# A change to a kernel

A Trainium2 kernel in raw Bass for eight cores. Each change is traced through the code before it is run; then its result is given, and at the end why.

## The inputs

From the reference program:

~~~python
kernel_name = 'mk_recurrent_d1_jaxref_4096_5c5c5e'
def setup_inputs(seed: int = 0):
    np.random.seed(seed)
    _w = jnp.asarray
    def _L0_attn_setup():
        import jax, jax.numpy as jnp
        import numpy as np
        BLOCK_H = 32
        BLOCK_W = 32
        N_FEAT = 4096
        K_FEAT = 4096
        key = jax.random.key(seed)
        k1, k2, k3 = jax.random.split(key, 3)
        data = jax.random.normal(k1, (4, 1024, K_FEAT), dtype=jnp.float32)
        weight = jax.random.normal(k2, (N_FEAT, K_FEAT), dtype=jnp.float32) * 0.02
        nb, kb = (N_FEAT // BLOCK_H, K_FEAT // BLOCK_W)
        block_pattern = jax.random.randint(k3, (nb, kb), 0, 2, dtype=jnp.int32)
        mask = jnp.repeat(jnp.repeat(block_pattern, BLOCK_H, axis=0), BLOCK_W, axis=1)
        return {'data': data, 'weight': weight, 'mask': mask}
    _L0_attn_in = _L0_attn_setup()
    def _L0_ffn_setup():
        import jax, jax.numpy as jnp
        import numpy as np
        HIDDEN = 4096
        INTER = 11008
        B, S = (2, 1024)
        key = jax.random.key(seed)
        ks = jax.random.split(key, 7)
        x = jax.random.normal(ks[0], (B, S, HIDDEN), dtype=jnp.float32)
        w_gate = jax.random.randint(ks[1], (INTER, HIDDEN), -127, 128, dtype=jnp.int32)
        w_up = jax.random.randint(ks[2], (INTER, HIDDEN), -127, 128, dtype=jnp.int32)
        w_down = jax.random.randint(ks[3], (HIDDEN, INTER), -127, 128, dtype=jnp.int32)
        s_gate = jax.random.uniform(ks[4], (INTER,), dtype=jnp.float32) * 0.02 + 0.001
        s_up = jax.random.uniform(ks[5], (INTER,), dtype=jnp.float32) * 0.02 + 0.001
        s_down = jax.random.uniform(ks[6], (HIDDEN,), dtype=jnp.float32) * 0.02 + 0.001
        return {'x': x, 'w_gate': w_gate, 's_gate': s_gate, 'w_up': w_up, 's_up': s_up, 'w_down': w_down, 's_down': s_down}
    _L0_ffn_in = _L0_ffn_setup()
    _d = {
        "L0_attn_data": _L0_attn_in["data"],
        "L0_attn_weight": _L0_attn_in["weight"],
        "L0_attn_mask": _L0_attn_in["mask"],
        "L0_ffn_w_gate": _L0_ffn_in["w_gate"],
        "L0_ffn_s_gate": _L0_ffn_in["s_gate"],
        "L0_ffn_w_up": _L0_ffn_in["w_up"],
        "L0_ffn_s_up": _L0_ffn_in["s_up"],
        "L0_ffn_w_down": _L0_ffn_in["w_down"],
        "L0_ffn_s_down": _L0_ffn_in["s_down"],
    }
    _x0 = _d["L0_attn_data"]
    _d["L0_attn_data"] = jax.random.normal(jax.random.fold_in(jax.random.key(seed), 1), (4, 2048, 4096), dtype=_x0.dtype)
    del _x0
    return _d
~~~

## The kernel

This version passes the check below.

~~~python
import numpy as np
import ml_dtypes
from contextlib import ExitStack
import concourse.bass as bass
import concourse.mybir as mybir
from concourse.bass_utils import run_bass_kernel_spmd
F32 = mybir.dt.float32
F16 = mybir.dt.float16
BF16 = mybir.dt.bfloat16
I32 = mybir.dt.int32
AF = mybir.ActivationFunctionType
ALU = mybir.AluOpType
AX = mybir.AxisListType
NCORES = 8
T = 1024
D = 4096
NI = 11008
NPR = 43
EPS = 1e-5
NA, NC = 2 * NPR, 16
UC, UD = NA, NA + NC
KCH = (15, 14, 14)
KOF = (0, 15, 29)
NU = UD + 48
BANK = (0, 1, 2, 0, 1, 2, 3)
SPROD = (0, 1, 2, 5, 6)
SIN = ((0, 1, 1), (2, 3, 1), (2, 1, 1), (3, 1, -1), (0, 2, -1))
TTS = (0, 4, 1, 5, 2, 6, 3, 7)
def kind(n):
    if n < UC:
        return "u" if n % 2 else "g"
    return "c" if n < UD else "d"
def npass(n):
    return (n - UD) // 16
def nks(n):
    return KCH[npass(n)] if n >= UD else 16
def build_nc():
    nc = bass.Bass("TRN2", target_bir_lowering=False)
    din = lambda n, s, d: nc.dram_tensor(n, s, d, kind="ExternalInput").ap()
    d_x = din("x", [T, D], F32)
    d_xT = din("xT", [16, 128, 2048], F32)
    d_hwt = din("hwt", [16, 4, 128, 2048], F32)
    d_mask = din("mask", [D, D], I32)
    d_hwg = din("hwg", [NPR, 4, 128, 2048], I32)
    d_hwu = din("hwu", [NPR, 4, 128, 2048], I32)
    d_hwd = [din(f"hwd{c}", [16, 4, 128, KCH[c] * 128], I32) for c in range(3)]
    d_sg = din("sgc", [128, NA], F32)
    d_su = din("suc", [128, NA], F32)
    d_sd = din("sdc", [128, 32], F32)
    d_e32 = din("e32f", [128, D], BF16)
    d_gm4 = din("gmat4", [128, 4], F32)
    d_idn = din("identh", [128, 128], F16)
    d_out = nc.dram_tensor("outT", [16, 128, 2048], F32, kind="ExternalOutput").ap()
    d_h = nc.dram_tensor("hcd", [7, 128, NPR * 512], BF16, kind="Internal").ap()
    d_s = nc.dram_tensor("sTd", [16, 128, 2048], BF16, kind="Internal").ap()
    d_pt = nc.dram_tensor("ptd", [16, 128, 2048], F32, kind="Internal").ap()
    with ExitStack() as top:
        sem = lambda n: top.enter_context(nc.semaphore(n))
        sems = lambda n, k: [sem(f"{n}{i}") for i in range(k)]
        cst_ld = sems("cst_ld", 5)
        x_ld = sems("x_ld", 6)
        sqv, rst, agg, nrm_a, nrm_p = sem("sqv"), sem("rst"), sem("agg"), sem("nrm_a"), sem("nrm_p")
        bns, rcp = sem("bns"), sem("rcp")
        ptr, xcp, xcmb = sem("ptr"), sem("xcp"), sem("xcmb")
        w_ld = sems("w_ld", 8)
        s_ok, prod, cp = sem("s_ok"), sem("prod"), sem("cp")
        q1, r1, q2, r2 = sem("q1"), sem("r1"), sem("q2"), sem("r2")
        t11, o11, t22, o22 = sem("t11"), sem("o11"), sem("t22"), sem("o22")
        sil_ok, hs, cmb, hc_st = sem("sil_ok"), sem("hs"), sem("cmb"), sem("hc_st")
        mk_ld = sems("mk_ld", 2)
        mred, mmm, mth, mex, mcp, e32_ld = (sem("mred"), sem("mmm"), sem("mth"), sem("mex"),
                                            sem("mcp"), sem("e32_ld"))
        wt_ld = sems("wt_ld", 3)
        wm, cc, s_st = sem("wm"), sem("cc"), sem("s_st")
        hx_ld = sems("hx_ld", 7)
        dcp, d21, d12 = sem("dcp"), sem("d21"), sem("d12")
        o_st = sems("o_st", 2)
        pt_ld, st_ld, xt_ld = sem("pt_ld"), sem("st_ld"), sem("xt_ld")
        gsl, fmul, fadd = sem("gsl"), sem("fmul"), sem("fadd")
        base = (nc.sbuf_base + 63) // 64 * 64
        at = lambda n, s, d, o: nc.alloc_sbuf_tensor_at(n, s, d, offset=base + o)
        K = 1024
        X = [at(f"X{i}", [128, 8192], F16, 16 * K * i) for i in range(7)]
        H = [at(f"H{i}", [128, 8192], BF16, 16 * K * i) for i in range(7)]
        f0 = 112 * K
        raw = [at(f"raw{i}", [128, 2048], BF16, f0 + 4 * K * i) for i in range(4)]
        f0 += 16 * K
        sg_c = at("sg_c", [128, NA], F32, f0)
        su_c = at("su_c", [128, NA], F32, f0 + 352)
        sd_c = at("sd_c", [128, 32], F32, f0 + 704)
        gm4 = at("gm4", [128, 4], F32, f0 + 832)
        idn = at("idn", [128, 128], F16, f0 + 864)
        bmf = at("bmf", [128, 128], BF16, f0 + 1120)
        red = [at(f"red{i}", [128, 128], F32, f0 + 1376 + 512 * i) for i in range(2)]
        bst = [at(f"bst{i}", [128, 48], F32, f0 + 2400 + 192 * i) for i in range(2)]
        mv = at("mv", [128, 16], F32, f0 + 2784)
        sqt = at("sqt", [128, 8], F32, f0 + 2848)
        rstd = at("rstd", [128, 8], F32, f0 + 2880)
        nmr = at("nmr", [128, 8], F32, f0 + 2912)
        epsc = at("epsc", [128, 1], F32, f0 + 2944)
        u0 = f0 + 3 * K
        xs = [at(f"xs{i}", [128, D], F32, u0 + o * K) for i, o in enumerate((16, 32, 0))]
        xn = [at(f"xn{i}", [128, D], F16, u0 + (48 + 8 * i) * K) for i in range(2)]
        tm12 = at("tm12", [128, 2048], F16, u0 + 64 * K)
        tm21 = at("tm21", [128, 2048], F16, u0 + 68 * K)
        S = [at(f"S{i}", [128, 2048], BF16, u0 + 4 * K * i) for i in range(4)]
        raw += [at(f"raw{4 + i}", [128, 2048], BF16, u0 + (16 + 4 * i) * K) for i in range(4)]
        m2, m5, m1 = [at(n, [128, 512], F32, u0 + o * K) for n, o in (("m2", 32), ("m5", 34), ("m1", 36))]
        C11 = at("C11", [128, 512], F32, u0 + 38 * K)
        C22 = at("C22", [128, 512], F32, u0 + 40 * K)
        st = at("st", [128, 2048], BF16, u0 + 38 * K)
        mk = [at(f"mk{i}", [128, 1024], I32, u0 + (42 + 4 * i) * K) for i in range(2)]
        e32 = at("e32", [128, D], BF16, u0 + 42 * K)
        me = at("me", [128, 4096], BF16, u0 + 50 * K)
        sil = at("sil", [128, 2048], F32, u0 + 58 * K)
        hc = at("hc", [128, 7 * 512], BF16, u0 + 66 * K)
        hb = at("hb", [128, 1024], BF16, u0 + 73 * K)
        wts = [at(f"wts{i}", [128, 2048], F32, u0 + o * K) for i, o in enumerate((42, 58, 66))]
        ot = [at(f"ot{i}", [128, 2048], F32, u0 + o * K) for i, o in enumerate((42, 58))]
        pt = at("pt", [128, 2048], F32, u0 + 50 * K)
        xt = at("xt", [128, 2048], F32, u0 + 66 * K)
        bk = [nc.alloc_psum_tensor(f"bk{i}", [128, 512], F32) for i in range(8)]
        trb = [b.bitcast(F16) for b in bk]
        def bank(n, s):
            return bk[(4 * n + s) % 7]
        def slot(n, b):
            return (4 * n + b) % 8
        def w_cnt(n, b):
            return 16 * sum(1 for m in range(n % 2, n + 1, 2) if kind(m) != "c")
        def x4(t, j):
            return t[:, :].rearrange("p (k t) -> p k t", t=512)[:, :, j * 128:(j + 1) * 128]
        def k16(t):
            return t[:, :].rearrange("p (k t) -> p k t", t=128)
        WT_SLOT = [0] * 4 + [(i + 1) % 3 for i in range(60)]
        WT_USE = [sum(1 for j in range(i + 1) if WT_SLOT[j] == WT_SLOT[i]) for i in range(64)]
        WT_PREV = [max([j for j in range(i) if WT_SLOT[j] == WT_SLOT[i]], default=None) for i in range(64)]
        with nc.Block("all") as blk:
            @blk.sync
            def _(sy):
                def xload(tt):
                    for h in range(2):
                        if tt >= 3:
                            sy.wait_ge(nrm_p if h else nrm_a, tt - 2)
                        sy.dma_start(xs[tt % 3][:, h * 2048:(h + 1) * 2048],
                                     d_x[TTS[tt] * 128:(TTS[tt] + 1) * 128, h * 2048:(h + 1) * 2048]
                                     ).then_inc(x_ld[2 * (tt % 3) + h], 16)
                xload(0)
                for i, (t, d) in enumerate([(idn, d_idn), (sg_c, d_sg), (su_c, d_su), (sd_c, d_sd),
                                            (gm4, d_gm4)]):
                    sy.dma_start(t[:, :], d).then_inc(cst_ld[i], 16)
                for tt in range(1, 8):
                    xload(tt)
                sy.wait_ge(nrm_a, 8)
                sy.wait_ge(nrm_p, 8)
                sy.wait_ge(ptr, 32)
                for c in range(128):
                    if c >= 2:
                        sy.wait_ge(mred, c - 1)
                    sy.dma_start(mk[c % 2][:, :],
                                 d_mask[(c // 4) * 128:(c // 4 + 1) * 128, (c % 4) * 1024:(c % 4 + 1) * 1024]
                                 ).then_inc(mk_ld[c % 2], 16)
                sy.wait_ge(mred, 128)
                sy.dma_start(e32[:, :], d_e32).then_inc(e32_ld, 16)
                for i in range(64):
                    if i == 0:
                        sy.wait_ge(mex, 8)
                    elif WT_PREV[i] is not None:
                        sy.wait_ge(wm, WT_PREV[i] + 1)
                    else:
                        sy.wait_ge(hs, 4 * NPR)
                        sy.wait_ge(cmb, 5 * NPR)
                        sy.wait_ge(hc_st, 16 * NPR)
                    sy.dma_start(wts[WT_SLOT[i]][:, :], d_hwt[i // 4, i % 4]
                                 ).then_inc(wt_ld[WT_SLOT[i]], 16)
                sy.wait_ge(hc_st, 16 * NPR)
                def hload(c, i):
                    sy.wait_ge(prod, 7 * (UD + 16 * c - 1) + i + 1)
                    sy.dma_start(H[i][:, 0:KCH[c] * 512],
                                 d_h[i, :, KOF[c] * 512:(KOF[c] + KCH[c]) * 512]).then_inc(hx_ld[i], 16)
                def pload(n):
                    v = (n - UD) % 16
                    first = n == UD + 16
                    if first:
                        sy.wait_ge(wm, 64)
                    else:
                        sy.wait_ge(d12, n - UD - 16)
                        sy.wait_ge(r2, n - UD - 16)
                    p = n - 16
                    sy.wait_ge(o_st[p % 2], 16 * ((p - UD) // 2 + 1))
                    sy.dma_start(pt[:, :], d_pt[v]).then_inc(pt_ld, 16)
                def sxload(n):
                    v = (n - UD) % 16
                    if n == UD + 32:
                        sy.wait_ge(s_st, 16 * 16)
                        sy.wait_ge(wm, 64)
                    else:
                        sy.wait_ge(fadd, 2 * (n - UD - 32))
                    sy.dma_start(st[:, :], d_s[v]).then_inc(st_ld, 16)
                    sy.dma_start(xt[:, :], d_xT[v]).then_inc(xt_ld, 16)
                for i in range(7):
                    hload(0, i)
                for c in (1, 2):
                    for i in range(5):
                        hload(c, i)
                    pload(UD + 16 * c)
                    for i in (5, 6):
                        hload(c, i)
                    for v in range(16):
                        if c == 2:
                            sxload(UD + 32 + v)
                        if v < 15:
                            pload(UD + 16 * c + v + 1)
                for i in range(2):
                    sy.wait_ge(o_st[i], 16 * 24)
            @blk.gpsimd
            def _(gp):
                def wload(n):
                    for b in range(4):
                        if n in (0, 1):
                            if n == 1:
                                gp.wait_ge(nrm_a, 7)
                                gp.wait_ge(nrm_p, 7)
                        else:
                            m = n - 2
                            gp.wait_ge(s_ok, 5 * m + (5, 4, 5, 4)[b])
                            if b in (1, 2):
                                gp.wait_ge(prod, 7 * m + (0, 4, 5)[b])
                        k = nks(n) * 128
                        if kind(n) == "d":
                            src = d_hwd[npass(n)][(n - UD) % 16, b]
                        else:
                            src = (d_hwg if kind(n) == "g" else d_hwu)[n // 2, b]
                        gp.dma_start(raw[slot(n, b)][:, 0:k], src).then_inc(w_ld[slot(n, b)], 16)
                for tt in range(8):
                    gp.wait_ge(rcp, tt + 1)
                    gp.wait_ge(x_ld[2 * (tt % 3) + 1], 16 * (tt // 3 + 1))
                    if tt >= 2:
                        gp.wait_ge(ptr, 4 * (tt - 2) + 4)
                    gp.tensor_scalar(xn[tt % 2][:, 2048:], xs[tt % 3][:, 2048:], mv[:, 2 * tt:2 * tt + 1],
                                     rstd[:, tt:tt + 1], ALU.subtract, ALU.mult).then_inc(nrm_p, 1)
                    if tt == 5:
                        wload(0)
                for n in range(1, NU):
                    if kind(n) != "c":
                        wload(n)
            @blk.tensor
            def _(te):
                te.wait_ge(cst_ld[0], 16)
                for tt in range(8):
                    for k in range(4):
                        te.wait_ge(nrm_p if k >= 2 else nrm_a, tt + 1)
                        if tt >= 2:
                            te.wait_ge(xcp, 4 * (tt - 2) + k + 1)
                        for c in range(8):
                            ins = te.transpose(trb[4 * (tt % 2) + k][:, c * 128:(c + 1) * 128],
                                               xn[tt % 2][:, (8 * k + c) * 128:(8 * k + c + 1) * 128],
                                               idn[:, :])
                        ins.then_inc(ptr, 1)
                te.wait_ge(cst_ld[4], 16)
                for n in range(NU):
                    kd = kind(n)
                    nk = nks(n)
                    for i in range(7):
                        if i in SPROD:
                            o = 5 * n + SPROD.index(i)
                            te.wait_ge(s_ok, o + 1)
                            A = S[o % 4]
                        else:
                            b = 1 if i == 3 else 2
                            if kd == "c":
                                te.wait_ge(wm, 4 * (n - UC) + b + 1)
                            else:
                                te.wait_ge(w_ld[slot(n, b)], w_cnt(n, b))
                            A = raw[slot(n, b)]
                        if n == 0:
                            if i < 2:
                                te.wait_ge(xcp, (26, 32)[i])
                            else:
                                te.wait_ge(xcmb, 15 + (0, 0, 2, 1, 3, 5, 4)[i])
                        if kd == "d" and (n - UD) % 16 == 0:
                            te.wait_ge(hx_ld[i], 16 * (npass(n) + 1))
                        B = H[i] if kd == "d" else X[i]
                        s = BANK[i]
                        if i in (0, 1, 2, 6):
                            e = 4 * n + s - 7
                            if e >= 0:
                                te.wait_ge(o22 if e % 4 in (1, 3) else o11, e // 4 + 1)
                        else:
                            te.wait_ge(cp, 3 * n + i - 2)
                        for k in range(nk):
                            ins = te.matmul(bank(n, s)[:, :], A[:, k * 128:(k + 1) * 128],
                                            B[:, k * 512:(k + 1) * 512],
                                            start=(k == 0 and i in (0, 1, 2, 6)), stop=(k == nk - 1),
                                            skip_group_check=True)
                        ins.then_inc(prod, 1)
                        if i == 0 and n < 2 * 40:
                            pr = n // 2
                            if kd == "u" and pr < 32:
                                te.wait_ge(mred, 4 * pr + 4)
                                if pr >= 1:
                                    te.wait_ge(mth, pr)
                                te.matmul(bk[7][:, 0:4], red[pr % 2][:, :], gm4[:, :],
                                          start=True, stop=True).then_inc(mmm, 1)
                            if kd == "g" and pr >= 32:
                                e = pr - 32
                                te.wait_ge(e32_ld, 16)
                                te.wait_ge(mth, 32)
                                if e >= 1:
                                    te.wait_ge(mcp, e)
                                for k in range(4):
                                    kt = 4 * e + k
                                    ins = te.matmul(bk[7][:, k * 128:(k + 1) * 128],
                                                    e32[:, kt * 128:(kt + 1) * 128], bmf[:, :],
                                                    start=True, stop=True, skip_group_check=True)
                                ins.then_inc(mex, 1)
            @blk.scalar
            def _(sc):
                def copies(tt):
                    jp, th = tt // 2, tt % 2
                    j = TTS[tt] % 4
                    for k in range(4):
                        sc.wait_ge(ptr, 4 * tt + k + 1)
                        if th == 0:
                            dst = x4(X[0], j)[:, 8 * k:8 * k + 8, :] if k < 2 else k16(tm21)[:, 8 * k - 16:8 * k - 8, :]
                        else:
                            dst = k16(tm12)[:, 8 * k:8 * k + 8, :] if k < 2 else x4(X[1], j)[:, 8 * k - 16:8 * k - 8, :]
                        if jp >= 1 and (th == 0) == (k >= 2):
                            sc.wait_ge(xcmb, 5 * jp)
                        sc.activation(dst, trb[4 * th + k][:, :].rearrange("p (k t) -> p k t", t=128),
                                      AF.Copy).then_inc(xcp, 1)
                for tt in range(8):
                    sc.wait_ge(agg, tt + 1)
                    sc.activation(sqt[:, tt:tt + 1], mv[:, 2 * tt + 1:2 * tt + 2], AF.Sqrt,
                                  bias=epsc[:, 0:1]).then_inc(sqv, 1)
                    sc.wait_ge(rst, tt + 1)
                    sc.wait_ge(x_ld[2 * (tt % 3)], 16 * (tt // 3 + 1))
                    if tt >= 2:
                        sc.wait_ge(ptr, 4 * (tt - 2) + 2)
                    sc.activation(xn[tt % 2][:, 0:2048], xs[tt % 3][:, 0:2048], AF.Identity,
                                  bias=nmr[:, tt:tt + 1], scale=rstd[:, tt:tt + 1]).then_inc(nrm_a, 1)
                    if tt >= 1:
                        copies(tt - 1)
                copies(7)
                sc.wait_ge(xcmb, 20)
                for n in range(NU):
                    kd = kind(n)
                    v = (n - UD) % 16
                    ps = npass(n) if kd == "d" else -1
                    sc.wait_ge(prod, 7 * n + 1)
                    if n >= 1:
                        sc.wait_ge(o11, n)
                    sc.activation(m2[:, :], bank(n, 0)[:, :], AF.Copy).then_inc(cp, 1)
                    if kd in "gc" and n >= 2 and n <= UC:
                        pr = n // 2 - 1
                        sc.wait_ge(cmb, 5 * pr + 5)
                        sc.dma_start(d_h[:, :, pr * 512:(pr + 1) * 512].rearrange("i p t -> p i t"),
                                     hc[:, :].rearrange("p (i t) -> p i t", i=7)).then_inc(hc_st, 16)
                    if n > UC and n <= UD:
                        sc.wait_ge(cc, 2 * (n - UC))
                        sc.wait_ge(o22, n)
                        sc.dma_start(d_s[n - 1 - UC], st[:, :]).then_inc(s_st, 16)
                    if n > UD and n <= UD + 32:
                        sc.wait_ge(o22, n)
                        if n <= UD + 16:
                            sc.wait_ge(dcp, 2 * (n - UD))
                        sc.dma_start(d_pt[(n - 1 - UD) % 16], ot[(n - 1) % 2][:, :]
                                     ).then_inc(o_st[(n - 1) % 2], 16)
                    sc.wait_ge(prod, 7 * n + 2)
                    sc.activation(m5[:, :], bank(n, 1)[:, :], AF.Copy).then_inc(cp, 1)
                    sc.wait_ge(prod, 7 * n + 3)
                    if n >= 1:
                        sc.wait_ge(o22, n)
                    sc.activation(m1[:, :], bank(n, 2)[:, :], AF.Copy).then_inc(cp, 1)
                    if kd == "g":
                        pr = n // 2
                        col = sg_c[:, 2 * pr:2 * pr + 1], sg_c[:, 2 * pr + 1:2 * pr + 2]
                        if 32 <= pr < 40:
                            e = pr - 32
                            sc.wait_ge(mex, e + 1)
                            sc.activation(
                                me[:, :].rearrange("p (n k b) -> p k n b", n=32, k=32)[:, 4 * e:4 * e + 4],
                                bk[7][:, :].rearrange("p (k n b) -> p k n b", k=4, n=32),
                                AF.Copy).then_inc(mcp, 1)
                        if n == 0:
                            sc.wait_ge(cst_ld[1], 16)
                        sc.wait_ge(prod, 7 * n + 4)
                        if pr >= 1:
                            sc.wait_ge(hs, 4 * pr)
                        sc.activation(sil[:, 1024:1536], bank(n, 0)[:, :], AF.Silu, scale=col[1]
                                      ).then_inc(sil_ok, 1)
                        sc.wait_ge(prod, 7 * n + 5)
                        sc.activation(sil[:, 512:1024], bank(n, 1)[:, :], AF.Silu, scale=col[0]
                                      ).then_inc(sil_ok, 1)
                        sc.wait_ge(o11, n + 1)
                        sc.activation(sil[:, 0:512], C11[:, :], AF.Silu, scale=col[0]).then_inc(sil_ok, 1)
                        sc.wait_ge(o22, n + 1)
                        sc.activation(sil[:, 1536:2048], C22[:, :], AF.Silu, scale=col[1]).then_inc(sil_ok, 1)
                    if kd == "c":
                        sc.wait_ge(prod, 7 * n + 4)
                        if n > UC:
                            sc.wait_ge(s_st, 16 * (n - UC))
                        else:
                            sc.wait_ge(hs, 4 * NPR)
                        sc.activation(st[:, 1024:1536], bank(n, 0)[:, :], AF.Copy).then_inc(cc, 1)
                        sc.wait_ge(prod, 7 * n + 5)
                        sc.activation(st[:, 512:1024], bank(n, 1)[:, :], AF.Copy).then_inc(cc, 1)
                    if ps == 0:
                        sc.wait_ge(prod, 7 * n + 4)
                        if n >= UD + 2:
                            sc.wait_ge(o_st[n % 2], 16 * ((n - UD) // 2))
                        else:
                            sc.wait_ge(wm, 64)
                        sc.activation(ot[n % 2][:, 1024:1536], bank(n, 0)[:, :], AF.Copy).then_inc(dcp, 1)
                        sc.wait_ge(prod, 7 * n + 5)
                        sc.activation(ot[n % 2][:, 512:1024], bank(n, 1)[:, :], AF.Copy).then_inc(dcp, 1)
                    if ps == 2:
                        col = sd_c[:, 2 * v:2 * v + 1], sd_c[:, 2 * v + 1:2 * v + 2]
                        o = ot[n % 2]
                        sc.wait_ge(d21, n - UD - 15)
                        sc.activation(o[:, 1024:1536], o[:, 1024:1536], AF.Silu, scale=col[1]).then_inc(gsl, 1)
                        sc.wait_ge(d12, n - UD - 15)
                        sc.activation(o[:, 512:1024], o[:, 512:1024], AF.Silu, scale=col[0]).then_inc(gsl, 1)
                        sc.wait_ge(o11, n + 1)
                        sc.activation(o[:, 0:512], o[:, 0:512], AF.Silu, scale=col[0]).then_inc(gsl, 1)
                        if v >= 1:
                            sc.wait_ge(fadd, 2 * v)
                            sc.dma_start(d_out[v - 1], ot[(n - 1) % 2][:, :]).then_inc(o_st[(n - 1) % 2], 16)
                        sc.wait_ge(o22, n + 1)
                        sc.activation(o[:, 1536:2048], o[:, 1536:2048], AF.Silu, scale=col[1]).then_inc(gsl, 1)
                sc.wait_ge(fadd, 32)
                sc.dma_start(d_out[15], ot[(NU - 1) % 2][:, :]).then_inc(o_st[(NU - 1) % 2], 16)
            @blk.vector
            def _(ve):
                ve.memset(epsc[:, :], EPS).then_inc(bns, 1)
                def stats(tt):
                    for g in range(8):
                        if g % 4 == 0:
                            ve.wait_ge(x_ld[2 * (tt % 3) + g // 4], 16 * (tt // 3 + 1))
                        ve.bn_stats(bst[tt % 2][:, 6 * g:6 * g + 6],
                                    xs[tt % 3][:, g * 512:(g + 1) * 512]).then_inc(bns, 1)
                    ve.wait_ge(bns, 1 + 8 * (tt + 1))
                    ve.bn_aggr(mv[:, 2 * tt:2 * tt + 2], bst[tt % 2][:, :]).then_inc(agg, 1)
                def rs(tt):
                    ve.wait_ge(sqv, tt + 1)
                    ve.reciprocal(rstd[:, tt:tt + 1], sqt[:, tt:tt + 1]).then_inc(rcp, 1)
                    ve.wait_ge(rcp, tt + 1)
                    ve.scalar_tensor_tensor(nmr[:, tt:tt + 1], mv[:, 2 * tt:2 * tt + 1], -1.0,
                                            rstd[:, tt:tt + 1], ALU.mult, ALU.mult).then_inc(rst, 1)
                def xcombos(tt):
                    j = TTS[tt] % 4
                    ve.wait_ge(xcp, 4 * tt + 4)
                    if tt % 2 == 0:
                        ve.tensor_tensor(x4(X[3], j), k16(tm21), x4(X[0], j), ALU.subtract).then_inc(xcmb, 1)
                    else:
                        ve.tensor_tensor(x4(X[2], j), x4(X[0], j), x4(X[1], j), ALU.add).then_inc(xcmb, 1)
                        ve.tensor_tensor(x4(X[4], j), k16(tm12), x4(X[1], j), ALU.subtract).then_inc(xcmb, 1)
                        ve.tensor_tensor(x4(X[6], j), x4(X[0], j), k16(tm12), ALU.add).then_inc(xcmb, 1)
                        ve.tensor_tensor(x4(X[5], j), k16(tm21), x4(X[1], j), ALU.add).then_inc(xcmb, 1)
                for tt in range(8):
                    stats(tt)
                    if tt >= 2:
                        xcombos(tt - 2)
                    rs(tt)
                xcombos(6)
                xcombos(7)
                def ssum(n, j):
                    if n >= NU:
                        return
                    b0, b1, sg = SIN[j]
                    for b in (b0, b1):
                        if kind(n) == "c":
                            ve.wait_ge(wm, 4 * (n - UC) + b + 1)
                        else:
                            ve.wait_ge(w_ld[slot(n, b)], w_cnt(n, b))
                    o = 5 * n + j
                    if o >= 4:
                        ve.wait_ge(prod, 7 * ((o - 4) // 5) + SPROD[(o - 4) % 5] + 1)
                    else:
                        ve.wait_ge(nrm_a, 8)
                        ve.wait_ge(nrm_p, 8)
                    k = nks(n) * 128
                    ve.tensor_tensor(S[o % 4][:, 0:k], raw[slot(n, b0)][:, 0:k], raw[slot(n, b1)][:, 0:k],
                                     ALU.add if sg > 0 else ALU.subtract).then_inc(s_ok, 1)
                def maskw(n, b):
                    i = 4 * (n - UC) + b
                    ve.wait_ge(wt_ld[WT_SLOT[i]], 16 * WT_USE[i])
                    ve.wait_ge(mcp, 8)
                    m = n - 2
                    ve.wait_ge(s_ok, 5 * m + (5, 4, 5, 4)[b])
                    if b in (1, 2):
                        ve.wait_ge(prod, 7 * m + (0, 4, 5)[b])
                    nt = 2 * (n - UC) + (1, 1, 0, 0)[b]
                    half = (0, 1, 0, 1)[b]
                    mb = bass.AP(me.ap().tensor, nt * 128 + half * 64, [[4096, 128], [1, 64], [0, 32]])
                    ve.tensor_tensor(raw[slot(n, b)][:, :].rearrange("p (a c) -> p a c", c=32),
                                     wts[WT_SLOT[i]][:, :].rearrange("p (a c) -> p a c", c=32),
                                     mb, ALU.mult).then_inc(wm, 1)
                def mreduce(c):
                    ve.wait_ge(mk_ld[c % 2], 16 * (c // 2 + 1))
                    if c >= 8:
                        ve.wait_ge(mmm, c // 4 - 1)
                    ve.tensor_reduce(red[(c // 4) % 2][:, (c % 4) * 32:(c % 4 + 1) * 32],
                                     mk[c % 2][:, :].rearrange("p (s e) -> p s e", e=32),
                                     AX.X, ALU.add).then_inc(mred, 1)
                def fin_mul(n):
                    o = ot[n % 2]
                    w = n - UD - 32
                    ve.wait_ge(gsl, 4 * w + 4)
                    ve.wait_ge(st_ld, 16 * (w + 1))
                    for h in range(2):
                        ve.tensor_tensor(o[:, h * 1024:(h + 1) * 1024], o[:, h * 1024:(h + 1) * 1024],
                                         st[:, h * 1024:(h + 1) * 1024], ALU.mult).then_inc(fmul, 1)
                def fin_add(n):
                    o = ot[n % 2]
                    w = n - UD - 32
                    ve.wait_ge(xt_ld, 16 * (w + 1))
                    for h in range(2):
                        ve.wait_ge(fmul, 2 * w + h + 1)
                        ve.tensor_tensor(o[:, h * 1024:(h + 1) * 1024], o[:, h * 1024:(h + 1) * 1024],
                                         xt[:, h * 1024:(h + 1) * 1024], ALU.add).then_inc(fadd, 1)
                for j in range(4):
                    ssum(0, j)
                for n in range(NU):
                    kd = kind(n)
                    pr = n // 2
                    ps = npass(n) if kd == "d" else -1
                    nxc = UC <= n + 1 < UD
                    o = ot[n % 2]
                    ssum(n, 4)
                    if nxc and n >= UC:
                        maskw(n + 1, 0)
                    if n == UC - 1:
                        maskw(UC, 2)
                    if nxc and n >= UC:
                        maskw(n + 1, 1)
                    ssum(n + 1, 0)
                    ve.wait_ge(cp, 3 * n + 2)
                    ve.tensor_tensor(m2[:, :], m2[:, :], m5[:, :], ALU.add).then_inc(q1, 1)
                    if nxc and n >= UC:
                        maskw(n + 1, 2)
                    if nxc:
                        maskw(n + 1, 3)
                    ssum(n + 1, 1)
                    ve.wait_ge(cp, 3 * n + 3)
                    ve.wait_ge(q1, n + 1)
                    ve.tensor_tensor(m1[:, :], m1[:, :], m2[:, :], ALU.subtract).then_inc(r1, 1)
                    if ps >= 1:
                        w = n - UD - 15
                        ve.wait_ge(pt_ld, 16 * w)
                        ve.wait_ge(r1, n + 1)
                        ve.tensor_tensor(m2[:, :], m2[:, :], pt[:, 0:512], ALU.subtract).then_inc(q2, 1)
                        ve.tensor_tensor(m1[:, :], m1[:, :], pt[:, 1536:2048], ALU.add).then_inc(r2, 1)
                    if kd == "g" and pr < 32:
                        mreduce(4 * pr)
                        mreduce(4 * pr + 1)
                    if kd == "u":
                        if pr < 32:
                            ve.wait_ge(mmm, pr + 1)
                            ve.tensor_scalar(bmf[:, 4 * pr:4 * pr + 4], bk[7][:, 0:4], 0.0, None,
                                             ALU.is_gt).then_inc(mth, 1)
                        if n == 1:
                            ve.wait_ge(cst_ld[2], 16)
                        ve.wait_ge(prod, 7 * n + 4)
                        ve.wait_ge(sil_ok, 4 * pr + 1)
                        if pr >= 1:
                            ve.wait_ge(cmb, 5 * pr)
                        ve.scalar_tensor_tensor(hb[:, 0:512], bank(n, 0)[:, :], su_c[:, 2 * pr + 1:2 * pr + 2],
                                                sil[:, 1024:1536], ALU.mult, ALU.mult).then_inc(hs, 1)
                    if ps >= 1:
                        ve.wait_ge(prod, 7 * n + 4)
                        ve.wait_ge(o_st[n % 2], 16 * ((n - UD) // 2))
                        ve.tensor_tensor(o[:, 1024:1536], bank(n, 0)[:, :], pt[:, 1024:1536],
                                         ALU.add).then_inc(d21, 1)
                    if ps == 2 and n > UD + 32:
                        fin_mul(n - 1)
                    if n == UC - 2:
                        maskw(UC, 0)
                    if kd == "g" and pr < 32:
                        mreduce(4 * pr + 2)
                        mreduce(4 * pr + 3)
                    if kd == "u":
                        ve.wait_ge(prod, 7 * n + 5)
                        ve.wait_ge(sil_ok, 4 * pr + 2)
                        ve.scalar_tensor_tensor(hb[:, 512:1024], bank(n, 1)[:, :], su_c[:, 2 * pr:2 * pr + 1],
                                                sil[:, 512:1024], ALU.mult, ALU.mult).then_inc(hs, 1)
                    if ps >= 1:
                        ve.wait_ge(prod, 7 * n + 5)
                        ve.tensor_tensor(o[:, 512:1024], bank(n, 1)[:, :], pt[:, 512:1024],
                                         ALU.add).then_inc(d12, 1)
                    if ps == 2 and n > UD + 32:
                        fin_add(n - 1)
                    ve.wait_ge(prod, 7 * n + 6)
                    ve.wait_ge(q1, n + 1)
                    if ps >= 1:
                        ve.wait_ge(q2, n - UD - 15)
                    ve.tensor_tensor(m2[:, :], bank(n, 2)[:, :], m2[:, :], ALU.subtract).then_inc(t11, 1)
                    if kd == "g":
                        ve.wait_ge(sil_ok, 4 * pr + 2)
                        dst = C11[:, :]
                    if kd == "u":
                        ve.wait_ge(sil_ok, 4 * pr + 4)
                        dst = C11[:, :]
                    if kd == "c":
                        ve.wait_ge(cc, 2 * (n - UC) + 2)
                        dst = st[:, 0:512]
                    if kd == "d":
                        if ps == 0:
                            ve.wait_ge(dcp, 2 * (n - UD) + 2)
                        dst = o[:, 0:512]
                    ve.wait_ge(t11, n + 1)
                    ve.tensor_tensor(dst, m2[:, :], bank(n, 0)[:, :], ALU.add).then_inc(o11, 1)
                    ssum(n + 1, 2)
                    if kd == "u":
                        ve.wait_ge(o11, n + 1)
                        if pr >= 1:
                            ve.wait_ge(hc_st, 16 * pr)
                        ve.scalar_tensor_tensor(hc[:, 0:512], C11[:, :], su_c[:, 2 * pr:2 * pr + 1],
                                                sil[:, 0:512], ALU.mult, ALU.mult).then_inc(hs, 1)
                        ve.wait_ge(hs, 4 * pr + 3)
                        ve.tensor_tensor(hc[:, 3072:3584], hc[:, 0:512], hb[:, 512:1024],
                                         ALU.add).then_inc(cmb, 1)
                        ve.tensor_tensor(hc[:, 1536:2048], hb[:, 0:512], hc[:, 0:512],
                                         ALU.subtract).then_inc(cmb, 1)
                    if n == UC - 2:
                        maskw(UC, 1)
                    ve.wait_ge(prod, 7 * n + 7)
                    ve.wait_ge(r1, n + 1)
                    if ps >= 1:
                        ve.wait_ge(r2, n - UD - 15)
                    ve.tensor_tensor(m1[:, :], bank(n, 3)[:, :], m1[:, :], ALU.add).then_inc(t22, 1)
                    dst = {"g": C22[:, :], "u": C22[:, :], "c": st[:, 1536:2048], "d": o[:, 1536:2048]}[kd]
                    ve.wait_ge(t22, n + 1)
                    ve.tensor_tensor(dst, m1[:, :], bank(n, 1)[:, :], ALU.add).then_inc(o22, 1)
                    ssum(n + 1, 3)
                    if kd == "u":
                        ve.wait_ge(o22, n + 1)
                        ve.scalar_tensor_tensor(hc[:, 512:1024], C22[:, :], su_c[:, 2 * pr + 1:2 * pr + 2],
                                                sil[:, 1536:2048], ALU.mult, ALU.mult).then_inc(hs, 1)
                        ve.wait_ge(hs, 4 * pr + 4)
                        ve.tensor_tensor(hc[:, 1024:1536], hc[:, 0:512], hc[:, 512:1024],
                                         ALU.add).then_inc(cmb, 1)
                        ve.tensor_tensor(hc[:, 2048:2560], hb[:, 512:1024], hc[:, 512:1024],
                                         ALU.subtract).then_inc(cmb, 1)
                        ve.tensor_tensor(hc[:, 2560:3072], hb[:, 0:512], hc[:, 512:1024],
                                         ALU.add).then_inc(cmb, 1)
                fin_mul(NU - 1)
                fin_add(NU - 1)
    nc.finalize()
    return nc
_NC_CACHE = None
def kernel(L0_attn_data, L0_attn_weight, L0_attn_mask, L0_ffn_w_gate, L0_ffn_s_gate,
           L0_ffn_w_up, L0_ffn_s_up, L0_ffn_w_down, L0_ffn_s_down):
    global _NC_CACHE
    asc = np.ascontiguousarray
    x2 = np.asarray(L0_attn_data, dtype=np.float32).reshape(NCORES * T, D)
    w = np.asarray(L0_attn_weight, dtype=np.float32)
    mask = asc(np.asarray(L0_attn_mask, dtype=np.int32))
    wg = np.asarray(L0_ffn_w_gate, dtype=np.int32)
    wu = np.asarray(L0_ffn_w_up, dtype=np.int32)
    wd = np.asarray(L0_ffn_w_down, dtype=np.int32)
    sg = np.asarray(L0_ffn_s_gate, dtype=np.float32)
    su = np.asarray(L0_ffn_s_up, dtype=np.float32)
    sd = np.asarray(L0_ffn_s_down, dtype=np.float32)
    def blocks(a):
        n = a.shape[0] // 256
        b = a.reshape(n, 2, 128, 2, 16, 128).transpose(0, 1, 3, 5, 4, 2)
        return asc(np.stack([b[:, 1, 0], b[:, 1, 1], b[:, 0, 0], b[:, 0, 1]], 1).reshape(n, 4, 128, 2048))
    wdr = wd.reshape(16, 2, 128, NPR, 2, 128)
    def dblocks(c):
        b = wdr[:, :, :, KOF[c]:KOF[c] + KCH[c]].transpose(0, 1, 4, 5, 3, 2)
        return asc(np.stack([b[:, 1, 0], b[:, 1, 1], b[:, 0, 0], b[:, 0, 1]], 1).reshape(16, 4, 128, KCH[c] * 128))
    c = np.arange(D)
    p = np.arange(128)[:, None]
    shared = dict(hwt=blocks(w), mask=mask, hwg=blocks(wg), hwu=blocks(wu),
                  hwd0=dblocks(0), hwd1=dblocks(1), hwd2=dblocks(2),
                  sgc=asc(sg.reshape(NA, 128).T), suc=asc(su.reshape(NA, 128).T),
                  sdc=asc(sd.reshape(32, 128).T),
                  e32f=(c // 32 == p).astype(ml_dtypes.bfloat16),
                  gmat4=(np.arange(4) == p // 32).astype(np.float32),
                  identh=np.eye(128, dtype=np.float16))
    in_maps = []
    for ci in range(NCORES):
        xc = asc(x2[ci * T:(ci + 1) * T])
        xT = asc(xc.T.reshape(16, 2, 128, 1024).transpose(0, 2, 1, 3).reshape(16, 128, 2048))
        in_maps.append(dict(x=xc, xT=xT, **shared))
    if _NC_CACHE is None:
        _NC_CACHE = build_nc()
    res = run_bass_kernel_spmd(_NC_CACHE, in_maps, core_ids=list(range(NCORES)))
    out = np.concatenate([np.asarray(r["outT"]).reshape(16, 128, 2, 1024).transpose(0, 2, 1, 3).reshape(D, T).T
                          for r in res.results], axis=0)
    return asc(out.reshape(4, 2048, D).astype(np.float32))
~~~

## The check

Each version is built for the chip and then run in the instruction-level simulator with its race detector on. The run must end, and the outputs must be finite and agree with the reference within bounds. A version can fail by a data race, a semaphore race, a deadlock, NaN or inf, wrong values, a read of memory that it has not written, or a refusal by the build. The simulator fills memory that was never written with NaN and refuses most reads of bytes that still belong to an earlier tile.

## Change 1, to the kernel above

~~~diff
--- before.py
+++ after.py
@@ -57,9 +57,9 @@
     with ExitStack() as top:
         sem = lambda n: top.enter_context(nc.semaphore(n))
         sems = lambda n, k: [sem(f"{n}{i}") for i in range(k)]
-        cst_ld = sems("cst_ld", 5)
+        cst_ld = sems("cst_ld", 6)
         x_ld = sems("x_ld", 6)
-        sqv, rst, agg, nrm_a, nrm_p = sem("sqv"), sem("rst"), sem("agg"), sem("nrm_a"), sem("nrm_p")
+        rst, agg, nrm_a, nrm_p = sem("rst"), sem("agg"), sem("nrm_a"), sem("nrm_p")
         bns, rcp = sem("bns"), sem("rcp")
         ptr, xcp, xcmb = sem("ptr"), sem("xcp"), sem("xcmb")
         w_ld = sems("w_ld", 8)
@@ -94,10 +94,9 @@
         red = [at(f"red{i}", [128, 128], F32, f0 + 1376 + 512 * i) for i in range(2)]
         bst = [at(f"bst{i}", [128, 48], F32, f0 + 2400 + 192 * i) for i in range(2)]
         mv = at("mv", [128, 16], F32, f0 + 2784)
-        sqt = at("sqt", [128, 8], F32, f0 + 2848)
+        mhalf = at("mhalf", [128, 1], F32, f0 + 2944)
         rstd = at("rstd", [128, 8], F32, f0 + 2880)
         nmr = at("nmr", [128, 8], F32, f0 + 2912)
-        epsc = at("epsc", [128, 1], F32, f0 + 2944)
         u0 = f0 + 3 * K
         xs = [at(f"xs{i}", [128, D], F32, u0 + o * K) for i, o in enumerate((16, 32, 0))]
         xn = [at(f"xn{i}", [128, D], F16, u0 + (48 + 8 * i) * K) for i in range(2)]
@@ -140,7 +139,9 @@
                 def xload(tt):
                     for h in range(2):
                         if tt >= 3:
-                            sy.wait_ge(nrm_p if h else nrm_a, tt - 2)
+                            sy.wait_ge(nrm_a, 2 * (tt - 3) + h + 1)
+                            if h:
+                                sy.wait_ge(nrm_p, tt - 2)
                         sy.dma_start(xs[tt % 3][:, h * 2048:(h + 1) * 2048],
                                      d_x[TTS[tt] * 128:(TTS[tt] + 1) * 128, h * 2048:(h + 1) * 2048]
                                      ).then_inc(x_ld[2 * (tt % 3) + h], 16)
@@ -150,7 +151,7 @@
                     sy.dma_start(t[:, :], d).then_inc(cst_ld[i], 16)
                 for tt in range(1, 8):
                     xload(tt)
-                sy.wait_ge(nrm_a, 8)
+                sy.wait_ge(nrm_a, 16)
                 sy.wait_ge(nrm_p, 8)
                 sy.wait_ge(ptr, 32)
                 for c in range(128):
@@ -218,7 +219,7 @@
                     for b in range(4):
                         if n in (0, 1):
                             if n == 1:
-                                gp.wait_ge(nrm_a, 7)
+                                gp.wait_ge(nrm_a, 14)
                                 gp.wait_ge(nrm_p, 7)
                         else:
                             m = n - 2
@@ -231,12 +232,19 @@
                         else:
                             src = (d_hwg if kind(n) == "g" else d_hwu)[n // 2, b]
                         gp.dma_start(raw[slot(n, b)][:, 0:k], src).then_inc(w_ld[slot(n, b)], 16)
+                gp.memset(mhalf[:, :], -0.5).then_inc(cst_ld[5], 1)
+                gp.wait_ge(cst_ld[5], 1)
                 for tt in range(8):
+                    gp.wait_ge(agg, 2 * tt + 2)
+                    gp.tensor_tensor(rstd[:, tt:tt + 1], mv[:, 2 * tt + 1:2 * tt + 2], mhalf[:, 0:1],
+                                     ALU.pow).then_inc(rcp, 1)
                     gp.wait_ge(rcp, tt + 1)
+                    gp.tensor_scalar(nmr[:, tt:tt + 1], mv[:, 2 * tt:2 * tt + 1], rstd[:, tt:tt + 1], -1.0,
+                                     ALU.mult, ALU.mult).then_inc(rst, 1)
                     gp.wait_ge(x_ld[2 * (tt % 3) + 1], 16 * (tt // 3 + 1))
                     if tt >= 2:
                         gp.wait_ge(ptr, 4 * (tt - 2) + 4)
-                    gp.tensor_scalar(xn[tt % 2][:, 2048:], xs[tt % 3][:, 2048:], mv[:, 2 * tt:2 * tt + 1],
+                    gp.tensor_scalar(xn[tt % 2][:, 3072:], xs[tt % 3][:, 3072:], mv[:, 2 * tt:2 * tt + 1],
                                      rstd[:, tt:tt + 1], ALU.subtract, ALU.mult).then_inc(nrm_p, 1)
                     if tt == 5:
                         wload(0)
@@ -248,7 +256,10 @@
                 te.wait_ge(cst_ld[0], 16)
                 for tt in range(8):
                     for k in range(4):
-                        te.wait_ge(nrm_p if k >= 2 else nrm_a, tt + 1)
+                        if k == 3:
+                            te.wait_ge(nrm_p, tt + 1)
+                        else:
+                            te.wait_ge(nrm_a, 2 * tt + (1, 1, 2)[k])
                         if tt >= 2:
                             te.wait_ge(xcp, 4 * (tt - 2) + k + 1)
                         for c in range(8):
@@ -329,15 +340,13 @@
                         sc.activation(dst, trb[4 * th + k][:, :].rearrange("p (k t) -> p k t", t=128),
                                       AF.Copy).then_inc(xcp, 1)
                 for tt in range(8):
-                    sc.wait_ge(agg, tt + 1)
-                    sc.activation(sqt[:, tt:tt + 1], mv[:, 2 * tt + 1:2 * tt + 2], AF.Sqrt,
-                                  bias=epsc[:, 0:1]).then_inc(sqv, 1)
                     sc.wait_ge(rst, tt + 1)
-                    sc.wait_ge(x_ld[2 * (tt % 3)], 16 * (tt // 3 + 1))
-                    if tt >= 2:
-                        sc.wait_ge(ptr, 4 * (tt - 2) + 2)
-                    sc.activation(xn[tt % 2][:, 0:2048], xs[tt % 3][:, 0:2048], AF.Identity,
-                                  bias=nmr[:, tt:tt + 1], scale=rstd[:, tt:tt + 1]).then_inc(nrm_a, 1)
+                    for lo, hi in ((0, 2048), (2048, 3072)):
+                        sc.wait_ge(x_ld[2 * (tt % 3) + lo // 2048], 16 * (tt // 3 + 1))
+                        if tt >= 2:
+                            sc.wait_ge(ptr, 4 * (tt - 2) + hi // 1024)
+                        sc.activation(xn[tt % 2][:, lo:hi], xs[tt % 3][:, lo:hi], AF.Identity,
+                                      bias=nmr[:, tt:tt + 1], scale=rstd[:, tt:tt + 1]).then_inc(nrm_a, 1)
                     if tt >= 1:
                         copies(tt - 1)
                 copies(7)
@@ -431,21 +440,17 @@
                 sc.dma_start(d_out[15], ot[(NU - 1) % 2][:, :]).then_inc(o_st[(NU - 1) % 2], 16)
             @blk.vector
             def _(ve):
-                ve.memset(epsc[:, :], EPS).then_inc(bns, 1)
                 def stats(tt):
                     for g in range(8):
                         if g % 4 == 0:
                             ve.wait_ge(x_ld[2 * (tt % 3) + g // 4], 16 * (tt // 3 + 1))
                         ve.bn_stats(bst[tt % 2][:, 6 * g:6 * g + 6],
                                     xs[tt % 3][:, g * 512:(g + 1) * 512]).then_inc(bns, 1)
-                    ve.wait_ge(bns, 1 + 8 * (tt + 1))
+                    ve.wait_ge(bns, 8 * (tt + 1))
                     ve.bn_aggr(mv[:, 2 * tt:2 * tt + 2], bst[tt % 2][:, :]).then_inc(agg, 1)
-                def rs(tt):
-                    ve.wait_ge(sqv, tt + 1)
-                    ve.reciprocal(rstd[:, tt:tt + 1], sqt[:, tt:tt + 1]).then_inc(rcp, 1)
-                    ve.wait_ge(rcp, tt + 1)
-                    ve.scalar_tensor_tensor(nmr[:, tt:tt + 1], mv[:, 2 * tt:2 * tt + 1], -1.0,
-                                            rstd[:, tt:tt + 1], ALU.mult, ALU.mult).then_inc(rst, 1)
+                    ve.wait_ge(agg, 2 * tt + 1)
+                    ve.tensor_scalar(mv[:, 2 * tt + 1:2 * tt + 2], mv[:, 2 * tt + 1:2 * tt + 2], EPS, None,
+                                     ALU.add).then_inc(agg, 1)
                 def xcombos(tt):
                     j = TTS[tt] % 4
                     ve.wait_ge(xcp, 4 * tt + 4)
@@ -460,7 +465,6 @@
                     stats(tt)
                     if tt >= 2:
                         xcombos(tt - 2)
-                    rs(tt)
                 xcombos(6)
                 xcombos(7)
                 def ssum(n, j):
@@ -476,7 +480,7 @@
                     if o >= 4:
                         ve.wait_ge(prod, 7 * ((o - 4) // 5) + SPROD[(o - 4) % 5] + 1)
                     else:
-                        ve.wait_ge(nrm_a, 8)
+                        ve.wait_ge(nrm_a, 16)
                         ve.wait_ge(nrm_p, 8)
                     k = nks(n) * 128
                     ve.tensor_tensor(S[o % 4][:, 0:k], raw[slot(n, b0)][:, 0:k], raw[slot(n, b1)][:, 0:k],
~~~

### Trace

1. The hunks in order.
 - `cst_ld` grows to 6; `sqv` goes.
 - `sqt` and `epsc` go; `mhalf` [128,1] F32 takes offset f0+2944.
 - `xload`: reuse waits become `nrm_a` 2*(tt-3)+h+1, plus `nrm_p` for h=1.
 - Sync, before the mask loads: `nrm_a` 8 to 16.
 - `wload(1)`: `nrm_a` 7 to 14.
 - GpSimd: memset of `mhalf`, then `rstd` by pow, `nmr`, and a narrower `xn[..][:, 3072:]`.
 - PE: transposes k=0,1,2 wait on `nrm_a`, k=3 on `nrm_p`.
 - ACT: the Sqrt goes; two Identity pieces, 0:2048 and 2048:3072, each raise `nrm_a`.
 - Vector: the memset and `rs` go; EPS is added in place to `mv`; `agg` rises twice per tile.
 - `ssum`: `nrm_a` 8 to 16.

2. Names and space. `mhalf` occupies the 4 bytes that `epsc` held, below `u0 = f0 + 3 * K` and past `nmr`, which ends at f0+2944. The constant loop covers five pairs, so `cst_ld[0..4]` belong to the DMAs, and `cst_ld[5]` has only the memset's +1. The semaphore total is unchanged. No printed line still uses `sqv`, `sqt`, `epsc` or `rs(`.

3. Are the Vector counts right? With the memset gone, `bns` rises by 8 per tile, and the wait is `8 * (tt + 1)`: 8 for tile 0, 32 for tile 3, 64 for tile 7. `bn_aggr` takes `agg` to 2tt+1, the engine waits for that value, and the in-place add on column 2tt+1 takes it to 2tt+2. The Trainium skill's Vector page warns that the drain does not protect a same-engine read-after-write; `ve.wait_ge(agg, 2 * tt + 1)` is the required wait. Tile tt+2 overwrites `bst[tt % 2]` after that wait too, so the aggregate has finished reading it. All `agg` increments come from one engine, separated by waits.

4. GpSimd chain for tile 0: wait `cst_ld[5]` 1, wait `agg` 2, then pow reads `mv[:, 1:2]` (var+EPS) and `mhalf`, writes `rstd[:, 0:1]`, and takes `rcp` to 1. The wait on `rcp` 1 precedes `nmr = mean * rstd * -1`, which takes `rst` to 1. At tile 7 these are `agg` 16, `rcp` 8, `rst` 8. Every operand is SBUF F32 at a multiple of 4 bytes, so the ban on GpSimd touching PSUM is not met. `tensor_scalar` takes one pointer and one immediate. The values equal the old ones: 1/sqrt(var+EPS), and -mean*rstd as the bias.

5. Is `ALU.pow` legal in `gp.tensor_tensor`? The Trainium skill does not say which ALU operations GpSimd's `tensor_tensor` accepts. The printed lines show an ordinary two-input elementwise op with equal [128,1] F32 shapes. The base is variance plus 1e-5, so it is positive, and the power is finite. No shown rule refuses it; it stays the residual doubt.

6. Column ownership of `xn`. ACT writes 0:2048 and 2048:3072; GpSimd writes 3072:4096. Transpose k reads columns 1024k to 1024k+1023. The waits are 2tt+1 for k=0,1, 2tt+2 for k=2, and `nrm_p` tt+1 for k=3. For tile 5 they are 11, 11, 12 and 6. ACT has issued two increments per tile in FIFO order, so 11 means tile 5's first piece and 12 its second. Each read has its writer.

7. Overwriting `xn[tt % 2]` from tile tt-2. The pieces wait for `ptr` 4*(tt-2)+2 and +3, as hi//1024 is 2 and 3. The first means k=0,1 of tile tt-2 finished, the second means k=2 finished. GpSimd waits for +4, so k=3 finished. For tt=2 these are 2, 3, 4; for tt=7 they are 22, 23, 24. PE is the only writer of `ptr`.

8. Reuse of `xs`. At tt=3, half 0 waits `nrm_a` 1, tile 0's first piece; half 1 waits `nrm_a` 2 and `nrm_p` 1. At tt=7 these are 9, 10 and 5, all tile 4. Do the bn_stats reads finish before the overwrite, now that `sqv` and the old `rs` are gone? The chain is `nrm_a` from ACT after `rst`, `rst` on GpSimd after `agg` 2tt+2, and that add after the full `bns` count. It closes for both halves. ACT's second piece reads half 1 and waits `x_ld[2 * (tt % 3) + 1]`, since lo // 2048 is 1.

9. Later aliases. raw4..raw7 lie over `xs[0]`, last used by tile 6: `nrm_a` 14 and `nrm_p` 7 are exactly its end. S lies over `xs[2]`, last used by tile 5, and is guarded by 16 and 8. `mk` lies over the tail of `xs[1]` and `xn[0]`, guarded by 16, 8 and `ptr` 32. The stage's remaining buffers keep their `xcmb` and `prod` waits. No old-scale `nrm_a` threshold remains.

10. Can the new order deadlock? Vector formerly did stats(tt), xcombos(tt-2), rs(tt); now rs(tt) is gone, so it waits on less. Middle trip, tt=5: ACT needs `rst` 6, which needs stats(5) and, on GpSimd, the preceding tile's work. Tile 4's GpSimd normalisation waits `ptr` 12, the tile 2 transposes; these need `xcp` through 4 from copies(0), done in ACT trip 1. ACT's own `ptr` thresholds for tile 5 are 14 and 15, needing `xcp` up to 7 from copies(1) and tile 3's normalisations. Copies(4) for k>=2 wait `xcmb` 10, that is xcombos(3), which follows stats(5) and needs `xcp` 16 from copies(3), in ACT trip 4. No cycle appears. `wload(0)` at tt=5 has no wait. The last copies(7) wait `xcmb` 15, met by xcombos(5) in Vector trip 7 after stats(7), whose loads need only tile 4 finished.

11. Weighing. The riskiest new access is the reload of `xs` while statistics could still be reading it; it closes through `ve.wait_ge(bns, 8 * (tt + 1))`, `gp.wait_ge(agg, 2 * tt + 2)` and `sc.wait_ge(rst, tt + 1)`. Counts, columns and aliases agree at every trip tried. The remaining risk is a refusal of pow on GpSimd, which nothing printed supports. A pass is expected.

Verdict before the run: it passes the check (chance of passing: 84 in 100).

### Result

The version passed the check. It also gave the right result on a Trainium2 chip.

## Why change 1 passed

A near version failed with a data race:

~~~text
RaceCondition: Single-core race (core 0)
READ(rstd_73) without proper synchronization with prior op WRITE(rstd_73) which is Pool instruction #6, but this READ is only synchronized with Pool instructions through #5.
Prior Instruction I-765 :  PL TensorTensor out=[dt.float32@rstd_73_set:[[8, 128], [1, 1]]] in=[dt.float32@mv_71_set+1:[[16, 128], [1, 1]], dt.float32@mhalf_72_set:[[1, 128], [1, 1]]] op=AluOpType.pow  update:S[rcp]++1
[cut]
~~~

From that version to this one:

~~~diff
--- before.py
+++ after.py
@@ -239,4 +239,5 @@
                     gp.tensor_tensor(rstd[:, tt:tt + 1], mv[:, 2 * tt + 1:2 * tt + 2], mhalf[:, 0:1],
                                      ALU.pow).then_inc(rcp, 1)
+                    gp.wait_ge(rcp, tt + 1)
                     gp.tensor_scalar(nmr[:, tt:tt + 1], mv[:, 2 * tt:2 * tt + 1], rstd[:, tt:tt + 1], -1.0,
                                      ALU.mult, ALU.mult).then_inc(rst, 1)
~~~

The place most easily broken is the new `rstd` chain on GpSimd. The pow writes `rstd[:, tt:tt + 1]`, and the very next Pool instruction, the `tensor_scalar` that makes `nmr`, reads that column as its scalar operand. Both are on one engine, so only a wait or an explicit drain orders the write's completion before the read. The line that does it is `gp.wait_ge(rcp, tt + 1)` between them: `rcp` is raised only by the pow, so tt+1 means column tt is written.

The near version differs by that line alone. Its message names the pow, I-765, as the prior `WRITE(rstd_73)`, Pool instruction #6, while the read is synchronized only through #5. The message does not print the reader. The `nmr` instruction is the first in Pool order to read that column, and ACT reads it only after `rst`, which `nmr` raises.

The rule comes from the message, which counts a same-engine Pool write as unordered until a wait covers it. In the kernel before the change Vector wrote `rstd`, and `ve.wait_ge(rcp, tt + 1)` stood before its reader.

The other risks close as well: `agg` reaches 2tt+2 only after EPS is added, ACT's pieces raise `nrm_a` twice per tile with every threshold rescaled, and an `xs` reload follows the statistics through `bns`, `agg` and `rst`.

The trace in hindsight. The forecast was right. Step 4 decided it: the wait on `rcp` 1 precedes `nmr`, the line whose absence raced in the near version. Step 11 named the `xs` reload as the riskiest access; it closes as step 8 says, but the near run points to `rstd`.

Step 9 holds too: the m2, m5, m1 area lies over `xs[1]`, and ACT writes it only after `sc.wait_ge(xcmb, 20)` and `sc.wait_ge(prod, 7 * n + 1)`, by which time all normalisations are finished.

The doubt of step 5, whether pow is accepted in GpSimd's `tensor_tensor`, rested on no page; the build and the chip run settle it.

To carry over. When a chain of small per-partition values moves to GpSimd, check that each instruction reading a column the previous Pool instruction wrote has a wait that covers that writer, or an explicit drain, between them.
